# A change to a kernel

A Trainium2 kernel in raw Bass. Each change is traced through the code before it is run; then its result is given, and at the end why.

## The inputs

The reference program's inputs, by name, type and shape:

~~~text
x: float32 [6250, 128]
src: int32 [106250]
dst: int32 [106250]
edge_weight: float32 [106250]
edge_weight1: float32 [106250, 1]
L0_gnn_Wl: float32 [128, 128]
L0_gnn_bl: float32 [128]
L0_gnn_Wr: float32 [128, 128]
L0_gnn_br: float32 [128]
L0_gnn_We: float32 [1, 128]
L0_gnn_att: float32 [128]
L0_gnn_bias_out: float32 [128]
L0_gnn_bn_gamma: float32 [128]
L0_gnn_bn_beta: float32 [128]
L1_gnn_msg_w: float32 [256, 128]
L1_gnn_msg_b: float32 [128]
L1_gnn_msg_g: float32 [128]
L1_gnn_msg_beta: float32 [128]
L1_gnn_upd_w: float32 [256, 128]
L1_gnn_upd_b: float32 [128]
L1_gnn_upd_g: float32 [128]
L1_gnn_upd_beta: float32 [128]
L1_gnn_gate_w: float32 [128, 1]
L1_gnn_gate_b: float32 [1]
~~~

## The kernel

This version passes the check below. Parts that the changes do not touch are left out, as marked.

~~~python
from contextlib import ExitStack
import concourse.bass as bass
from concourse import mybir
F32 = mybir.dt.float32
I32 = mybir.dt.int32
I16 = mybir.dt.int16
BF16 = mybir.dt.bfloat16
ALU = mybir.AluOpType
ACT = mybir.ActivationFunctionType
AX_X = mybir.AxisListType.X
P = 128
N = 6250
D = 128
# ... lines 14 to 44 left out
def gnn_layers(nc, a, out):
    with ExitStack() as ctx:
# ... lines 47 to 88 left out
        msg_w = sb("msg_w", [P, 2, D])
        msg_wc = sb("msg_wc", [P, 2 * D])
        msg_b = sb("msg_b", [P, 2 * D])
# ... lines 92 to 99 left out
        wmean = sb("wmean", [P, 4])
# ... lines 101 to 204 left out
        s_wa = sem("s_wa")
        s_wb = sem("s_wb")
# ... lines 207 to 228 left out
        s_centred = sem("s_centred")
# ... lines 230 to 316 left out
        def ge(eng, s, v):
            if type(v) is not int or v > 0:
# ... lines 319 to 335 left out
        def value(eng, ap, top):
            settle(eng)
            return nc.values_load(ap, engines=[eng.engine], min_val=0, max_val=top,
                                  skip_runtime_bounds_check_because="the list is built within these bounds")
        def load_rec(eng, s, k, u):
            c = value(eng, pair_list[bass.ds(k, 1), 0:1], NCH)
            eng.dma_start(rec[:, u, :].rearrange("p (f t) -> p f t", f=3),
                          rec_rows[bass.ds(c, 1), :, :].rearrange("a f (p t) -> p (a f) t", t=T)).then_inc(s.rec[u], 16)
        def counted(eng, ap, least, most):
            loaded = eng.alloc_register(f"loaded_{nc.next_id()}")
            bounded = eng.alloc_register(f"count_{nc.next_id()}")
            eng.reg_load(loaded, ap)
            eng.reg_alu(bounded, loaded, least, ALU.max)
            eng.free_register(loaded)
            return bass.RuntimeValue.of_register_unchecked(bounded, min_val=least, max_val=most)
        def pair_count(eng):
            return counted(eng, counts[0:1, 0:1], NCH - 3 * U, NCH * WINDOWS) + 2 * U
        def block_count(eng):
            return counted(eng, counts[0:1, 1:2], 1, BLOCKS)
        def all_pairs(eng, slot, last, tail):
            for k in range(U):
                slot(k, k, None)
            with eng.Fori(U, last, U) as k:
                for u in range(U):
                    slot(k + u, u, None)
            for u in range(U + tail):
                slot(last + u, u % U, u - U)
        def there(k, lag, end):
            if end is not None:
                return end - lag < 0
            return type(k) is not int or k - lag >= 0
        fields = [a["src"], a["dst"], a["edge_weight"], a["edge_weight1"].rearrange("e a -> (e a)")]
        def load_field(eng, f):
            to = raw if f < 2 else raw.bitcast(F32)
            v = fields[f]
            for c0, c1 in CHUNK_ROWS:
                eng.dma_start(to[c0:c1, f, :], v[c0 * CH:c1 * CH].rearrange("(c e) -> c e", e=CH)).then_inc(s_edges[f], 16)
            eng.dma_start(to[FULL_CH:FULL_CH + 1, f, 0:REST_E], row_of(v[FULL_CH * CH:E])).then_inc(s_edges[f], 16)
        first_weights = [
            (w_lr[:, 0:D], a["L0_gnn_Wl"]), (w_lr[:, D:2 * D], a["L0_gnn_Wr"]),
            (b_lr[:, 0:D], row_of(a["L0_gnn_bl"]).to_broadcast([P, D])),
            (b_lr[:, D:2 * D], row_of(a["L0_gnn_br"]).to_broadcast([P, D])),
        ]
# ... lines 379 to 384 stand in the diff
            (msg_b[:, D:2 * D], row_of(a["L1_gnn_msg_b"]).to_broadcast([P, D])),
            (msg_g[:, :], row_of(a["L1_gnn_msg_g"]).to_broadcast([P, D])),
            (msg_beta[:, :], row_of(a["L1_gnn_msg_beta"]).to_broadcast([P, D])),
            (upd_w[:, 0:D], a["L1_gnn_upd_w"][0:D, :]), (upd_m[:, :], a["L1_gnn_upd_w"][D:2 * D, :]),
            (upd_w[:, D:D + 1], a["L1_gnn_gate_w"]),
            (upd_b[:, :], row_of(a["L1_gnn_upd_b"]).to_broadcast([P, D])),
            (gate_b[:, :], row_of(a["L1_gnn_gate_b"]).to_broadcast([P, 1])),
# ... lines 392 to 398 stand in the diff
            for q in range(NQ):
                for p0, p1 in NODE_ROWS:
                    sp.dma_start(node_x[p0:p1, q * QT:(q + 1) * QT, :],
                                 node_cols(a["x"], p0, p1, q * QT, (q + 1) * QT)).then_inc(s_x[q], 16)
            sp.wait_ge(s_padded, 1)
            for f in (0, 2, 3):
                load_field(sp, f)
            def store_rows(n, g):
                t0, t1 = GROUPS[g]
                sp.wait_ge(s_row, n * NGX + g + 1)
                for p0, p1 in NODE_ROWS:
                    sp.dma_start(node_cols(src_table[n], p0, p1, t0, t1),
                                 rows[p0:p1, g % 3, 0, 0:t1 - t0, :]).then_inc(s_src_out[g % 3], 16)
                for p0, p1 in NODE_ROWS:
                    sp.dma_start(node_cols(dst_table[n], p0, p1, t0, t1),
                                 rows[p0:p1, g % 3, 1, 0:t1 - t0, :]).then_inc(s_dst_out[g % 3], 16)
            def pair_of(k):
                settle(sp)
                _, (c, b) = nc.values_load_multi_w_load_instructions(
                    pair_list[bass.ds(k, 1), 0:2], engines=[sp.engine], min_val=0, max_val=N,
                    skip_runtime_bounds_check_because="the list is built within these bounds")
                return nc.s_assert_within(c, 0, NCH, skip_runtime_bounds_check_because="the list counts the chunks"), b
            def load_dst(s, k, v, c):
                sp.dma_start(pair_info[:, v, :], pair_list[bass.ds(k, 1), :].to_broadcast([P, 4])).then_inc(s.dst[v], 16)
                sp.dma_start(dstb[0:W, v, :], dst_perm[bass.ds(c, 1), :].to_broadcast([W, CH])).then_inc(s.dst[v], 16)
            def load_window(n, s, v, b):
                sp.dma_start(dwin[0:W, v, :], dst_table[n][bass.ds(b, W), :]).then_inc(s.win[v], 16)
            def load_pair(n, s, k, v):
                c, b = pair_of(k)
                load_dst(s, k, v, c)
                load_window(n, s, v, b)
                return c
            def load_ew(c, v):
                sp.dma_start(oht[W:P, v, :], ew_perm[bass.ds(c, 1), :, :].rearrange("a s e -> (a s) e")).then_inc(gat.ew[v], 16)
            def state_rows(n, b):
                return state0[bass.ds(b, W), :] if n == 0 else state1[bass.ds(b, W), :]
            def width(n):
                return SW if n == 0 else D
            def feed(n, s):
                back = 2 - n
                def slot(k, u, end):
                    v = u % 2
                    w = (u - back) % 2
                    if n == 0 and type(k) is int and k == 2:
# ... lines 443 to 562 left out
        def _(pool):
# ... lines 564 to 589 left out
            def gather_pair(n, s, k, u):
                pool.wait_ge(s.rec[u], turns(s, k, u, U, 16, last))
                table = (a["x"], x1_rows)[n] if type(k) is int and k == 0 else src_table[n]
                for b, (t0, t1) in enumerate(BLK):
                    if type(k) is not int or k >= U:
# ... lines 595 to 614 left out
            for to, v in other_weights:
                pool.dma_start(to, v).then_inc(s_wb, 16)
# ... lines 617 to 630 left out
            def first_slot(k, u, end):
                if type(k) is not int or k > 0:
# ... lines 633 to 640 left out
            def second_slot(k, u, end):
                if type(k) is int and k == 1:
# ... lines 643 to 694 left out
        def _(pe):
            pe.wait_ge(s_ident, 1)
            pe.wait_ge(s_wa, NWA * 16)
# ... lines 698 to 702 left out
            def gat_message(k, u, b):
# ... lines 704 to 714 left out
                if type(k) is int and k == 0:
# ... lines 716 to 791 left out
            pe.wait_ge(s_centred, 1)
            tables(pe, 1, msg_wc)
            msg_bank = banks[0:4]
            def msg_message(k, u, b):
# ... lines 796 to 799 left out
                    pe.wait_ge(s.oh, k + 1)
                    pe.wait_ge(s.split, k + 1)
                ge(pe, s.hg, nth(k - 1, b) + 1)
                ge(pe, s.sq, nth(k - 1, b) + 1)
                if type(k) is int and k == 0:
                    pe.wait_ge(s_row, raw_group(1, b) + 1)
                pe.wait_ge(s.xg[u][b], turns(s, k, u, U, 16 * (t1 - t0), last))
                nc.tensor.matmul(msg_bank[b][:, cols], ident[:, :], xg[:, u, t0 * P:t1 * P], start=True, stop=False,
                                 skip_group_check=True)
                for t in range(t0, t1):
                    j = t - t0
                    for p in range(3):
                        i = nc.tensor.matmul(msg_bank[b][:, j * P:(j + 1) * P], oht[0:W, v, t * P:(t + 1) * P], dws[0:W, v, p, :],
                                             start=False, stop=(t == t1 - 1 and p == 2), skip_group_check=True)
                i.then_inc(s.m, 1)
            def msg_sums(k, u, b):
                s = msg
                t0, t1 = BLK[b]
                pe.wait_ge(s.zr, nth(k, b) + 1)
                if b == 0:
                    pe.wait_ge(s.pm, 2 * k + 2)
                    ge(pe, s.state, k - 1)
                for t in range(t0, t1):
                    j = t - t0
                    i = nc.tensor.matmul(sum_bank[u % 2][0:W, 0:D], pm[:, u % 2, t, 0:W], zr[:, b, j * P:(j + 1) * P],
                                         start=(t == 0), stop=(t == T - 1), skip_group_check=True)
                i.then_inc(s.sum, 1)
            def own_in_bank(g):
                t0, t1 = GROUPS[g]
                ge(pe, s_gain, g - NZ + 1)
                nc.tensor.matmul(z_bank(g)[:, 0:t1 - t0, :], ident[0:PP, 0:PP], node_h[:, t0:t1, :], start=True, stop=False,
                                 skip_group_check=True)
            def msg_slot(k, u, end):
                for b in range(NB):
                    if there(k, 0, end):
                        msg_message(k, u, b)
                    lagged(msg_sums, k, u, b, 3, end)
                    if end == -2 and b < 2:
                        own_in_bank(2 + b)
            def update_own(g):
                t0, t1 = GROUPS[g]
                pe.wait_ge(s_row, NGX + NG)
                ge(pe, s_zh, g - 1)
                for t in range(t0, t1):
                    i = nc.tensor.matmul(rows_ps[g % 2][0:PP, t - t0, 0:D + 1], feat_h[:, t, :], upd_w[:, :], start=True, stop=True)
                i.then_inc(s_u, 1)
            pe.wait_ge(s_wb, NWB * 16)
            pe.wait_ge(s_centred, 2)
            for g in range(NG):
                update_own(g)
                if g in RAW_TURN:
                    raw_turn(pe, 1, RAW_TURN.index(g))
                if g in RAW_PROJECT:
                    raw_project(pe, 1, RAW_PROJECT.index(g), msg_wc)
            pe.wait_ge(s_zh, NG)
            all_pairs(pe, msg_slot, last, 1)
            pe.wait_ge(msg.sq, (last + U) * NB)
            for g in (0, 1):
                own_in_bank(g)
            pe.wait_ge(msg.state, last + U)
            for g in (4, 5):
                own_in_bank(g)
            def turn_msg(g):
                t0, t1 = GROUPS[g]
                pe.wait_ge(s_x[piece_of(t1)], 96)
                ge(pe, s_mt, g - 1)
                for t in range(t0, t1):
                    i = nc.tensor.transpose(turn_ps[g % 2][:, t - t0, 0:PP], msum[0:PP, t, :], ident[0:PP, 0:PP])
                i.then_inc(s_mtr, 1)
            def update(g):
                t0, t1 = GROUPS[g]
                pe.wait_ge(s_mt, g + 1)
                for t in range(t0, t1):
                    i = nc.tensor.matmul(z_bank(g)[:, t - t0, :], mt[:, g % 2, t - t0, 0:PP], upd_m[:, :],
                                         start=False, stop=(t == t1 - 1), skip_group_check=True)
                i.then_inc(s_u, 1)
            turn_msg(0)
            for g in range(NG):
                if g + 1 < NG:
                    turn_msg(g + 1)
                if g >= NZ:
                    own_in_bank(g)
                update(g)
        HALVES = [(0, 2 * QT), (2 * QT, NT)]
        PARTS = [[(0, QT), (QT, 2 * QT), (2 * QT, NT)], HALVES]
        PART0 = [0, len(PARTS[0]) + 1, len(PARTS[0]) + len(PARTS[1]) + 2]
        STAT0 = [0, NT + T]
        def raw_part(n):
            return PART0[n] + len(PARTS[n])
        def part_of(n, g):
            return next(h for h, (t0, t1) in enumerate(PARTS[n]) if GROUPS[g][1] <= t1)
        OUT_PARTS = [(g, min(g + 2, NG)) for g in range(0, NG, 2)]
        def out_part(g):
# ... lines 893 to 901 left out
        def _(act):
            for to, v in first_weights:
                act.dma_start(to, v).then_inc(s_wa, 16)
# ... lines 905 to 986 left out
                ge(act, s.m, nth(k - 2, NB))
                nc.scalar.activation(dws[0:W, v, 0, :], dwin[0:W, v, :], ACT.Copy).then_inc(s.hi, 1)
            def split_mid(s, k, u):
                act.wait_ge(s.res, k + 1)
                nc.scalar.activation(dws[0:W, u % 2, 1, :], dres[0:W, :], ACT.Copy).then_inc(s.mid, 1)
            def gat_low(k, u, b):
                s = gat
                t0, t1 = BLK[b]
                cols = slice(0, (t1 - t0) * P)
                act.wait_ge(s.m, nth(k, b) + 1)
                ge(act, s.act, nth(k, b))
                nc.scalar.activation(m_low[:, cols], m_bank[b % 2][:, cols], ACT.Copy, scale=SLOPE).then_inc(s.low, 1)
            def gat_exp(k, u, b):
                s = gat
                t0, t1 = BLK[b]
                act.wait_ge(s.nloc, k + 1)
                ge(act, s.ptt, nth(k, b) - 1)
                if b == 0:
                    ge(act, s.state, k - 1)
                nc.scalar.activation(prob_wt[0:W, b % 2, 0:(t1 - t0) * P], neg_l[0:W, u % 2, t0 * P:t1 * P], ACT.Exp,
                                     bias=nloc[0:W, u:u + 1], scale=-1.0, accum_out=dens[0:W, u % 2, b:b + 1]).then_inc(s.pt, 1)
            def gat_prob(k, u, b):
                s, c = gat, b % 2
                t0, t1 = BLK[b]
                n = t1 - t0
                act.wait_ge(s.ptt, nth(k, b) + 1)
                ge(act, s.sum, nth(k, b) - 1)
                nc.scalar.activation(prob[:, c, 0:n, 0:W], turn_bank[c].rearrange("p (j w) -> p j w", w=P)[:, 0:n, 0:W],
                                     ACT.Copy).then_inc(s.prob, 1)
            def gat_shift(k, u):
                s = gat
                act.wait_ge(s.sh, 2 * k + 2)
                ge(act, s.state, k)
                nc.scalar.activation(eshift[0:W, :], shift[0:W, :], ACT.Exp).then_inc(s.esh, 1)
            def gat_slot(k, u, end):
                for b in range(NB):
                    if there(k, 0, end):
                        gat_low(k, u, b)
                    if b == 2 and there(k, 2, end):
                        gat_shift(k - 2, (u - 2) % U)
                    lagged(gat_prob, k, u, b, 6, end)
                    if b == 0 and there(k, -1, end):
                        split_high(gat, k + 1, (u + 1) % U)
# ... lines 1030 to 1035 stand in the diff
            def gelu(g):
                t0, t1 = GROUPS[g]
# ... lines 1038 to 1043 stand in the diff
            nc.scalar.activation(bn_s[:, 0:1], bn_mv[:, 1:2], ACT.Sqrt, bias=eps_col[:, :]).then_inc(s_bn_std, 1)
            act.wait_ge(s_scale, 2)
            for g, (t0, t1) in enumerate(GROUPS):
                nc.scalar.activation(feat_y[:, t0:t1, :], feat_y[:, t0:t1, :], ACT.Identity,
                                     bias=bn_s[:, 3:4], scale=bn_s[:, 2:3]).then_inc(s_ys, 1)
            tables_of(1)
            msg_bank = banks[0:4]
            def msg_squares(k, u, b):
                s, c = msg, b % 2
                t0, t1 = BLK[b]
                act.wait_ge(s.hg, nth(k, b) + 1)
                ge(act, s.z, nth(k, b) - 1)
                for j in range(t1 - t0):
                    i = nc.scalar.activation(sq[:, j * P:(j + 1) * P], msg_bank[b][:, j * P:(j + 1) * P], ACT.Square, accum_out=var_e[:, c, j:j + 1])
                i.then_inc(s.sq, 1)
                act.wait_ge(s.sq, nth(k, b) + 1)
                nc.scalar.activation(std_e[:, c, 0:t1 - t0], var_e[:, c, 0:t1 - t0], ACT.Sqrt, bias=eps_col[:, :],
                                     scale=1.0 / D).then_inc(s.std, 1)
            def msg_relu(k, u, b):
                s = msg
                t0, t1 = BLK[b]
                cols = slice(0, (t1 - t0) * P)
                act.wait_ge(s.z, nth(k, b) + 1)
                ge(act, s.sum, nth(k - 1, b) + 1)
                nc.scalar.activation(zr[:, b, cols], xz[:, b % 2, cols], ACT.Relu).then_inc(s.zr, 1)
            BETA_PAIRS = (-4, -3, -2)
            def gated_offset(t):
                i = nc.scalar.activation(gated_beta[:, t, :], upd_beta[0:PP, :], ACT.Copy, scale=gate[:, t:t + 1])
                if t == NT - 1:
                    i.then_inc(s_scaled, 1)
            def msg_slot(k, u, end):
                for b in range(NB):
                    if there(k, 0, end):
                        msg_squares(k, u, b)
                    lagged(msg_relu, k, u, b, 1, end)
                    if b == 0 and there(k, -1, end):
                        split_high(msg, k + 1, (u + 1) % U)
                    if b == 2 and there(k, -1, end):
                        split_mid(msg, k + 1, (u + 1) % U)
                    if end in BETA_PAIRS:
                        n = BETA_PAIRS.index(end) * NB + b
                        for t in range(n * NT // 12, (n + 1) * NT // 12):
                            gated_offset(t)
# ... lines 1087 to 1138 left out
        def _(dve):
            chain = [0]
            def link(i):
                chain[0] += 1
                i.then_inc(s_dve, 1)
                dve.wait_ge(s_dve, chain[0])
            def layer_norm_scale(n, h):
# ... lines 1146 to 1150 left out
                dve.tensor_tensor(la, ve, vo, ALU.add)
                link(dve.tensor_tensor(lb, me, mo, ALU.subtract))
                link(dve.tensor_tensor(lb, lb, lb, ALU.mult))
                link(dve.scalar_tensor_tensor(out=la, in0=lb, scalar=D / 4.0, in1=la, op0=ALU.mult, op1=ALU.add))
                link(dve.tensor_scalar(la, la, 1.0 / D, None, ALU.mult))
                dve.tensor_tensor(nm, me, mo, ALU.add)
                dve.drain().then_inc(s_var, 1)
                dve.wait_ge(s_sqrt, PART0[n] + h + 1)
                link(dve.reciprocal(rs, lb))
                dve.scalar_tensor_tensor(out=nm, in0=nm, scalar=-0.5, in1=rs, op0=ALU.mult, op1=ALU.mult).then_inc(s_norm_scale, 1)
            def row_stats(rows_of, t):
                dve.bn_stats(stats[:, t, :], rows_of[:, t, :]).then_inc(s_stats, 1)
            def add_bias(n, g, bias):
                t0, t1 = GROUPS[g]
                nt = t1 - t0
                if n == 0 and g == 0:
                    dve.wait_ge(s_wa, NWA * 16)
# ... lines 1168 to 1170 left out
                for h in range(2):
                    f = slice(h * D, (h + 1) * D)
                    i = dve.tensor_tensor(rows[0:PP, g % 3, h, 0:nt, :], rows_ps[g % 2][0:PP, 0:nt, f],
                                          bias[0:PP, f].unsqueeze(1).to_broadcast([PP, nt, D]), ALU.add)
                i.then_inc(s_row, 1)
            def raw_scale(n, s):
# ... lines 1177 to 1182 left out
                dve.tensor_tensor(raw_a[:, :], ve, vo, ALU.add)
                link(dve.tensor_tensor(raw_b[:, :], me, mo, ALU.subtract))
                link(dve.tensor_tensor(raw_b[:, :], raw_b[:, :], raw_b[:, :], ALU.mult))
                link(dve.scalar_tensor_tensor(out=raw_a[:, :], in0=raw_b[:, :], scalar=D / 4.0, in1=raw_a[:, :], op0=ALU.mult, op1=ALU.add))
                link(dve.tensor_scalar(raw_a[:, :], raw_a[:, :], 1.0 / D, None, ALU.mult))
                dve.tensor_tensor(raw_nmr[:, :], me, mo, ALU.add)
                dve.drain().then_inc(s_var, 1)
                dve.wait_ge(s_sqrt, raw_part(n) + 1)
                link(dve.reciprocal(raw_rstd[:, :], raw_b[:, :]))
                dve.scalar_tensor_tensor(out=raw_nmr[:, :], in0=raw_nmr[:, :], scalar=-0.5, in1=raw_rstd[:, :], op0=ALU.mult,
                                         op1=ALU.mult).then_inc(s_norm_scale, 1)
            def raw_rows(n, b, bias):
# ... lines 1195 to 1197 left out
                dve.tensor_tensor(xg[:, 0, t0 * P:t1 * P].rearrange("p (j f) -> p j f", f=D),
                                  raw_bank[b][:, 0:nt * P].rearrange("p (j f) -> p j f", f=D),
                                  bias[:, 0:D].unsqueeze(1).to_broadcast([P, nt, D]), ALU.add).then_inc(s_row, 1)
# ... lines 1201 to 1208 left out
            dve.drain().then_inc(s_padded, 1)
            dve.memset(eps_col[:, :], EPS)
            dve.memset(msg_b[:, 0:D], 0.0)
# ... lines 1212 to 1227 left out
            def chunk_spans():
                dve.wait_ge(s_dstf, 1)
                dve.tensor_reduce(cstat[0:NCH, 0:1], dst_f[0:NCH, 0:REST_E], AX_X, ALU.min)
                dve.tensor_reduce(cspan[0:FULL_CH, 3:4], dst_f[0:FULL_CH, REST_E:CH], AX_X, ALU.min)
            def chunk_greatest():
                link(dve.tensor_reduce(cspan[0:NCH, 0:1], dst_f[0:NCH, :], AX_X, ALU.max))
                link(dve.tensor_tensor(cstat[0:FULL_CH, 0:1], cstat[0:FULL_CH, 0:1], cspan[0:FULL_CH, 3:4], ALU.min))
            def chunk_windows():
                sp_, q_, r_ = (cspan[0:NCH, i:i + 1] for i in range(3))
                link(dve.tensor_tensor(sp_, sp_, cstat[0:NCH, 0:1], ALU.subtract))
                link(dve.tensor_scalar(sp_, sp_, 0.0, None, ALU.max))
                link(dve.tensor_scalar(q_, sp_, 1.0 / W, None, ALU.mult))
                link(dve.tensor_copy(cint[0:NCH, :], q_))
                link(dve.tensor_copy(q_, cint[0:NCH, :]))
                link(dve.scalar_tensor_tensor(out=r_, in0=q_, scalar=-float(W), in1=sp_, op0=ALU.mult, op1=ALU.add))
                t_ = cspan[0:NCH, 3:4]
                link(dve.tensor_scalar(t_, r_, float(W), None, ALU.is_ge))
                link(dve.tensor_tensor(q_, q_, t_, ALU.add))
                link(dve.tensor_scalar(t_, r_, 0.0, None, ALU.is_lt))
                link(dve.tensor_tensor(q_, q_, t_, ALU.subtract))
                dve.tensor_scalar(cstat[0:NCH, 1:2], q_, 1.0, None, ALU.add).then_inc(s_cstat, 1)
            def count_pairs():
                dve.wait_ge(s_crow, 1)
                link(dve.tensor_copy(crow[:, :, 0:NCH], banks[7][:, 0:2 * P].rearrange("p (q c) -> p q c", q=2)[:, :, 0:NCH]))
                link(dve.tensor_tensor_scan(ends, crow[:, 1, 0:NCH], zeros_c, 0.0, ALU.add, ALU.add))
                link(dve.tensor_tensor(first, ends, crow[:, 1, 0:NCH], ALU.subtract))
                link(dve.scalar_tensor_tensor(out=first, in0=first, scalar=-float(W), in1=crow[:, 0, 0:NCH], op0=ALU.mult,
                                              op1=ALU.add))
                link(dve.tensor_scalar(pf[0:1, 0:1], ends[0:1, NCH - 1:NCH], -1.0, None, ALU.add))
                link(dve.tensor_copy(pi[0:1, 0:1], pf[0:1, 0:1]))
                link(dve.tensor_scalar(pi[0:1, 0:1], pi[0:1, 0:1], 2, 2, ALU.logical_shift_right, ALU.logical_shift_left))
                link(dve.tensor_scalar(counts[:, 0:1], pi[0:1, 0:1], 2 * U, None, ALU.subtract))
                link(dve.tensor_scalar(pf[0:1, 1:2], pi[0:1, 0:1], U + P - 1.0, None, ALU.add))
                link(dve.tensor_copy(pi[0:1, 1:2], pf[0:1, 1:2]))
                link(dve.tensor_scalar(counts[:, 1:2], pi[0:1, 1:2], 7, None, ALU.logical_shift_right))
                dve.drain().then_inc(s_counts, 1)
                dve.wait_ge(s_iota, 4)
            def rest_of_weights(h):
                ew = raw[0:NCH + 1, 3, :].bitcast(F32).rearrange("c (p t) -> c t p", t=T)
                left = ewl[0:NCH + 1, :].rearrange("c (t p) -> c t p", t=T)
                dve.wait_ge(s_padrow, 3)
                dve.wait_ge(s_edges[3], 48)
                dve.wait_ge(s_ewp, 2 * h + 1)
                if h == 0:
                    dve.tensor_tensor(left, ew, ewp[0:NCH + 1, 0, :].rearrange("c (t p) -> c t p", t=T), ALU.subtract).then_inc(s_ewp, 1)
# ... lines 1273 to 1279 stand in the diff
                dve.tensor_tensor(we_part[:, 2, :], we_row[:, :], we_part[:, 1, :], ALU.subtract).then_inc(s_we, 1)
            def list_block(kb):
                ge(dve, s_blk, kb * 2)
                dve.tensor_scalar(hit, ends, k_col[:, :], None, ALU.is_le, ALU.add, accum_out=lcol[:, 0:1]).then_inc(s_blk1, 1)
                dve.wait_ge(s_blk1, kb * 3 + 1)
                dve.scalar_tensor_tensor(out=hit2, in0=iota_c[:, :], scalar=lcol[:, 0:1], in1=first, op0=ALU.is_equal,
                                         op1=ALU.mult, accum_out=lcol[:, 1:2]).then_inc(s_blk1, 1)
                dve.wait_ge(s_blk1, kb * 3 + 2)
                dve.scalar_tensor_tensor(out=lcol[:, 2:3], in0=k_col[:, :], scalar=float(W), in1=lcol[:, 1:2],
                                         op0=ALU.mult, op1=ALU.add).then_inc(s_blk1, 1)
                dve.wait_ge(s_blk1, kb * 3 + 3)
                dve.tensor_scalar(lcol[:, 3:4], lcol[:, 2:3], float(N), None, ALU.min).then_inc(s_blk2, 1)
                dve.tensor_scalar(k_col[:, :], k_col[:, :], float(P), None, ALU.add).then_inc(s_blk, 1)
                dve.wait_ge(s_blk2, kb + 1)
                ge(dve, s_list, kb * 16)
                dve.tensor_copy(lout[:, 0:1], lcol[:, 0:1])
                dve.tensor_copy(lout[:, 1:2], lcol[:, 3:4])
                dve.tensor_copy(lout[:, 3:4], lcol[:, 3:4])
                dve.tensor_copy(lout[:, 2:3].bitcast(F32), lcol[:, 3:4]).then_inc(s_blk, 1)
                dve.wait_ge(s_blk, kb * 2 + 2)
                settle(dve)
                dve.drain().then_inc(s_blk3, 1)
            last = 0
            tables(0, b_lr, {0: opening, 1: lambda: x_stats(3), 2: later_columns, 3: chunk_spans, 4: chunk_greatest,
                             5: chunk_windows, 7: count_pairs, 8: lambda: list_block(0)})
            raw_scale(0, gat)
            rest_of_weights(0)
            edge_row_parts()
            blocks = block_count(dve)
# ... lines 1309 to 1315 stand in the diff
            link(dve.tensor_reduce(wmean[:, 2:3], msg_b[:, D:2 * D], AX_X, ALU.add))
            link(dve.tensor_scalar(wmean[:, 0:3], wmean[:, 0:3], 1.0 / D, None, ALU.mult))
            for h in range(2):
                link(dve.tensor_scalar(msg_wc[:, h * D:(h + 1) * D], msg_w[:, h, :], wmean[:, h:h + 1], None, ALU.subtract))
            link(dve.tensor_scalar(msg_b[:, D:2 * D], msg_b[:, D:2 * D], wmean[:, 2:3], None, ALU.subtract))
            dve.drain().then_inc(s_centred, 1)
            rest_of_weights(1)
            for b in range(NB):
                raw_rows(0, b, b_lr)
            dve.wait_ge(s_rec, 6 * 16)
            dve.wait_ge(s_dpout, 32)
            dve.wait_ge(s_ews, 32)
            dve.wait_ge(s_list, blocks * 16)
            settle(dve)
            def lagged(stage, k, u, b, lag, end):
                back = -((b - lag) // NB)
                if there(k, back, end):
                    stage(k - back, (u - back) % U, (b - lag) % NB)
            m_bank, logit_bank = banks[0:2], banks[2:4]
            sum_bank = [banks[6], banks[7]]
            def one_hot(s, k, u):
                v = u % 2
                dve.wait_ge(s.dst[v], turns(s, k, v, 2, 32, last))
                dve.tensor_tensor(node_id[:, v:v + 1], iota_p[:, :], pair_info[:, v, 2:3].bitcast(F32), ALU.add).then_inc(s.id, 1)
                dve.wait_ge(s.id, k + 1)
                ge(dve, s.m, nth(k - 2, NB))
                if s is gat:
                    dve.tensor_scalar(oht[0:W, v, :], dstb[0:W, v, :], node_id[0:W, v:v + 1], None, ALU.is_equal, ALU.add,
                                      accum_out=cloc[0:W, u:u + 1]).then_inc(s.oh, 1)
                else:
                    dve.tensor_scalar(oht[0:W, v, :], dstb[0:W, v, :], node_id[0:W, v:v + 1], None, ALU.is_equal).then_inc(s.oh, 1)
            def mask(k, u, b):
                s, v = gat, u % 2
                cols = slice(BLK[b][0] * P, BLK[b][1] * P)
                dve.wait_ge(s.id, k + 1)
                dve.tensor_scalar(nmask[0:W, v, cols], dstb[0:W, v, cols], node_id[0:W, v:v + 1], BIG, ALU.not_equal,
                                  ALU.mult).then_inc(s.mask, 1)
            def split_rest(s, k, u):
                v = u % 2
                dve.wait_ge(s.hi, k + 1)
                ge(dve, s.split, k)
                dve.tensor_tensor(dres[0:W, :], dwin[0:W, v, :], dws[0:W, v, 0, :], ALU.subtract).then_inc(s.res, 1)
            def split_low(s, k, u):
                v = u % 2
                dve.wait_ge(s.mid, k + 1)
                dve.tensor_tensor(dws[0:W, v, 2, :], dres[0:W, :], dws[0:W, v, 1, :], ALU.subtract).then_inc(s.split, 1)
            def gat_leaky(k, u, b):
                s, c = gat, b % 2
                t0, t1 = BLK[b]
                cols = slice(0, (t1 - t0) * P)
                dve.wait_ge(s.low, nth(k, b) + 1)
                ge(dve, s.logit, nth(k, b) - 1)
                dve.tensor_tensor(act_m[:, c, cols], m_bank[c][:, cols], m_low[:, cols], ALU.max).then_inc(s.act, 1)
            def gat_max(k, u, b):
# ... lines 1370 to 1375 left out
                dve.tensor_tensor_reduce(neg_l[0:W, v, t0 * P:t1 * P], logit_bank[b % 2][0:W, 0:(t1 - t0) * P],
                                         nmask[0:W, v, t0 * P:t1 * P], 1.0, BIG, ALU.add, ALU.min,
                                         nlocs[0:W, v, b:b + 1]).then_inc(s.negl, 1)
                if b == NB - 1:
                    dve.wait_ge(s.negl, nth(k, NB))
                    ge(dve, s.state, k - 3)
                    dve.tensor_reduce(nloc[0:W, u:u + 1], nlocs[0:W, v, :], AX_X, ALU.min).then_inc(s.nloc, 1)
            def gat_merge(k, u):
# ... lines 1384 to 1390 left out
                dve.tensor_tensor(st_out[0:W, v, C_CNT:C_CNT + 1], st_in[0:W, v, C_CNT:C_CNT + 1], cloc[0:W, u:u + 1], ALU.add)
                dve.wait_ge(s.nnew, k + 1)
                new = st_out[0:W, v, C_NMAX:C_NMAX + 1]
                dve.tensor_tensor(shift[0:W, 0:1], new, st_in[0:W, v, C_NMAX:C_NMAX + 1], ALU.subtract).then_inc(s.sh, 1)
                dve.tensor_tensor(shift[0:W, 1:2], new, nloc[0:W, u:u + 1], ALU.subtract).then_inc(s.sh, 1)
            def gat_add(k, u):
                s, v = gat, u % 2
                dve.wait_ge(s.sum, nth(k, NB))
                dve.tensor_reduce(den[0:W, v:v + 1], dens[0:W, v, :], AX_X, ALU.add).then_inc(s.part, 1)
                dve.wait_ge(s.esh, k + 1)
                dve.tensor_scalar(part[0:W, 0:D], sum_bank[v][0:W, 0:D], eshift[0:W, 1:2], None, ALU.mult).then_inc(s.part, 1)
                dve.wait_ge(s.part, 3 * k + 2)
                dve.tensor_scalar(part[0:W, D:D + 1], den[0:W, v:v + 1], eshift[0:W, 1:2], None, ALU.mult).then_inc(s.part, 1)
                dve.wait_ge(s.part, 3 * k + 3)
                dve.scalar_tensor_tensor(out=st_out[0:W, v, 0:D + 1], in0=st_in[0:W, v, 0:D + 1], scalar=eshift[0:W, 0:1],
                                         in1=part[0:W, :], op0=ALU.mult, op1=ALU.add)
                dve.drain().then_inc(s.state, 1)
            def gat_slot(k, u, end):
                for b in range(NB):
                    if there(k, 0, end):
                        gat_leaky(k, u, b)
                    lagged(gat_max, k, u, b, 1, end)
                    if b == 1 and there(k, 2, end):
                        gat_merge(k - 2, (u - 2) % U)
                    if there(k, -1, end):
                        if b == 1:
                            split_rest(gat, k + 1, (u + 1) % U)
                            one_hot(gat, k + 1, (u + 1) % U)
                        if b >= 2:
                            mask(k + 1, (u + 1) % U, 2 * b - 4)
                            mask(k + 1, (u + 1) % U, 2 * b - 3)
                        if b == 3:
                            split_low(gat, k + 1, (u + 1) % U)
                    if b == 2 and there(k, 2, end):
                        gat_add(k - 2, (u - 2) % U)
            one_hot(gat, 0, 0)
            for b in range(NB):
                mask(0, 0, b)
            split_rest(gat, 0, 0)
            split_low(gat, 0, 0)
            all_pairs(dve, gat_slot, last, 2)
            def attention(q):
                t0, t1 = PIECES[q]
                dve.wait_ge(s_x[q], 64)
                rows_q = st_all[0:PP, t0:t1, :]
                f = factor[:, t0:t1]
                link(dve.tensor_scalar(f, rows_q[:, :, C_DEN], 1e-16, None, ALU.add))
                link(dve.reciprocal(f, f))
                link(dve.scalar_tensor_tensor(out=f, in0=rows_q[:, :, C_NMAX], scalar=BIG / 10, in1=f, op0=ALU.is_lt, op1=ALU.mult))
                dve.tensor_copy(cnt[:, t0:t1], rows_q[:, :, C_CNT])
                dve.tensor_tensor(rows_q[:, :, 0:D], rows_q[:, :, 0:D], f.unsqueeze(2).to_broadcast([PP, t1 - t0, D]),
                                  ALU.mult).then_inc(s_att, 1)
            def batch_stats(g):
                t0, t1 = GROUPS[g]
                dve.wait_ge(s_gelu, g + 1)
# ... lines 1446 to 1451 stand in the diff
                while done < NG and t_end(done) <= PIECES[q][0]:
                    batch_stats(done)
                    done += 1
            for g in range(done, NG):
                batch_stats(g)
            dve.wait_ge(s_bnst, NG)
            dve.bn_aggr(bn_mv[:, :], bn_st[:, :, :].rearrange("p c s -> p (c s)")).then_inc(s_bn, 1)
            dve.wait_ge(s_bn_std, 1)
            link(dve.reciprocal(bn_s[:, 1:2], bn_s[:, 0:1]))
            dve.tensor_tensor(bn_s[:, 2:3], bn_s[:, 1:2], bn_gamma[:, :], ALU.mult).then_inc(s_scale, 1)
            dve.wait_ge(s_scale, 1)
            link(dve.tensor_tensor(bn_s[:, 1:2], bn_s[:, 2:3], bn_mv[:, 0:1], ALU.mult))
            dve.tensor_tensor(bn_s[:, 3:4], bn_beta[:, :], bn_s[:, 1:2], ALU.subtract).then_inc(s_scale, 1)
            link(dve.tensor_scalar(factor[:, :], cnt[:, :], 1e-8, None, ALU.add))
            link(dve.reciprocal(factor[:, :], factor[:, :]))
            link(dve.scalar_tensor_tensor(out=factor[:, :], in0=cnt[:, :], scalar=0.0, in1=factor[:, :], op0=ALU.is_gt, op1=ALU.mult))
            dve.sem_inc(s_factor, 1)
            def add_x(g):
                t0, t1 = GROUPS[g]
                dve.wait_ge(s_yb, g + 1)
                dve.tensor_tensor(node_x[:, t0:t1, :], turn_ps[g % 2][0:PP, 0:t1 - t0, :], node_x[:, t0:t1, :],
                                  ALU.add).then_inc(s_x1, 1)
            def x1_stats(g):
                t0, t1 = GROUPS[g]
                dve.wait_ge(s_x1, g + 1)
                for t in range(t0, t1):
                    row_stats(node_x, t)
                if t1 == HALVES[0][1]:
                    layer_norm_scale(1, 0)
            add_x(0)
            for g in range(NG):
                if g + 1 < NG:
                    add_x(g + 1)
                x1_stats(g)
            layer_norm_scale(1, 1)
            def update_means():
                dve.tensor_reduce(umean[:, 0:1], upd_w[:, 0:D], AX_X, ALU.add)
                dve.tensor_reduce(umean[:, 1:2], upd_m[:, :], AX_X, ALU.add)
                link(dve.tensor_reduce(umean[:, 2:3], upd_b[:, :], AX_X, ALU.add))
                link(dve.tensor_scalar(umean[:, 0:3], umean[:, 0:3], 1.0 / D, None, ALU.mult))
            def update_centred():
                for q, weights in enumerate((upd_w[:, 0:D], upd_m[:, :], upd_b[:, :])):
                    i = dve.tensor_scalar(weights, weights, umean[:, q:q + 1], None, ALU.subtract)
                i.then_inc(s_centred, 1)
            tables(1, msg_b, {2: update_means, 4: update_centred})
            raw_scale(1, msg)
            def own_part(g):
# ... lines 1499 to 1501 left out
                dve.tensor_scalar(rest[:, t0:t1], gate[:, t0:t1], -1.0, 1.0, ALU.mult, ALU.add).then_inc(s_rest, 1)
                dve.wait_ge(s_rest, g + 1)
                dve.scalar_tensor_tensor(out=node_h[:, t0:t1, :], in0=node_h[:, t0:t1, :], scalar=0.0,
                                         in1=rest[:, t0:t1].unsqueeze(2).to_broadcast([PP, nt, D]), op0=ALU.max,
                                         op1=ALU.mult).then_inc(s_held, 1)
                dve.wait_ge(s_held, 2 * g + 1)
                dve.tensor_tensor(node_x[:, t0:t1, :], node_x[:, t0:t1, :], node_h[:, t0:t1, :], ALU.add).then_inc(s_held, 1)
                dve.wait_ge(s_held, 2 * g + 2)
                dve.tensor_tensor(node_h[:, t0:t1, :], rows_ps[g % 2][0:PP, 0:nt, 0:D],
                                  upd_b[0:PP, :].unsqueeze(1).to_broadcast([PP, nt, D]), ALU.add).then_inc(s_zh, 1)
            dve.wait_ge(s_centred, 2)
            dve.wait_ge(s_x1_out, NG * 32)
            for g in range(NG):
                own_part(g)
                if g in RAW_ROWS:
                    raw_rows(1, RAW_ROWS.index(g), msg_b)
            msg_bank = banks[0:4]
            def msg_relative(k, u):
# ... lines 1520 to 1522 left out
                dve.tensor_scalar(rel[:, v, :], rec[:, u, T:2 * T], pair_info[:, v, 2:3].bitcast(F32), None,
                                  ALU.subtract).then_inc(s.rel, 1)
            PM = [(0, BLK[1][1]), (BLK[1][1], T)]
            def msg_prob(k, u, h):
# ... lines 1527 to 1529 left out
                for t in range(*PM[h]):
                    i = dve.tensor_scalar(pm[:, v, t, 0:W], iota_w[:, :], rel[:, v, t:t + 1], rec[:, u, 2 * T + t:2 * T + t + 1],
                                          ALU.is_equal, ALU.mult)
                i.then_inc(s.pm, 1)
            def msg_scale(k, u, b):
# ... lines 1535 to 1539 left out
                dve.tensor_tensor(hgs[:, c, 0:nt * P].rearrange("p (j f) -> p j f", f=D),
                                  msg_bank[b][:, 0:nt * P].rearrange("p (j f) -> p j f", f=D),
                                  msg_g[:, :].unsqueeze(1).to_broadcast([P, nt, D]), ALU.mult).then_inc(s.hg, 1)
            def msg_norm(k, u, b):
# ... lines 1544 to 1551 left out
                for j in range(nt):
                    i = dve.scalar_tensor_tensor(out=xz[:, c, j * P:(j + 1) * P], in0=hgs[:, c, j * P:(j + 1) * P],
                                                 scalar=rstd_e[:, c, j:j + 1], in1=msg_beta[:, :], op0=ALU.mult, op1=ALU.add)
                i.then_inc(s.z, 1)
            def msg_add(k, u):
# ... lines 1557 to 1560 left out
                dve.scalar_tensor_tensor(out=st_out[0:W, v, 0:D], in0=sum_bank[v][0:W, 0:D], scalar=fac_in[0:W, v:v + 1],
                                         in1=st_in[0:W, v, 0:D], op0=ALU.mult, op1=ALU.add).then_inc(s.state, 1)
# ... lines 1563 to 1587 left out
            def gain(g):
                t0, t1 = GROUPS[g]
                dve.wait_ge(s_squares, g + 1)
                dve.tensor_tensor(msum[0:PP, t0:t1, :], z_bank(g)[:, 0:t1 - t0, :],
                                  upd_g[0:PP, :].unsqueeze(1).to_broadcast([PP, t1 - t0, D]), ALU.mult).then_inc(s_gain, 1)
            def gated_scale(p):
# ... lines 1594 to 1596 left out
                dve.tensor_tensor(nmr[:, t0:t1], rstd[:, t0:t1], gate[:, t0:t1], ALU.mult).then_inc(s_norm_scale, 1)
            def finish(g):
                t0, t1 = GROUPS[g]
                rows_g = msum[0:PP, t0:t1, :]
                if g in SCALED_ACT:
                    dve.wait_ge(s_scaled, SCALED_ACT.index(g) + 2)
                    i = dve.tensor_tensor(rows_g, rows_g, gated_beta[:, t0:t1, :], ALU.add)
                else:
                    dve.wait_ge(s_gain, g + 1)
                    dve.wait_ge(s_norm_scale, PART0[2] + out_part(g) + 1)
                    for t in range(t0, t1):
                        i = dve.scalar_tensor_tensor(out=msum[0:PP, t, :], in0=msum[0:PP, t, :], scalar=nmr[:, t:t + 1],
                                                     in1=gated_beta[:, t, :], op0=ALU.mult, op1=ALU.add)
                i.then_inc(s_offset, 1)
                dve.wait_ge(s_offset, g + 1)
                dve.scalar_tensor_tensor(out=node_x[:, t0:t1, :], in0=rows_g, scalar=0.0, in1=node_x[:, t0:t1, :], op0=ALU.max,
                                         op1=ALU.add).then_inc(s_fin, 1)
# ... lines 1614 to 1644 left out
~~~

## The check

Each version is built for the chip and then run in the instruction-level simulator with its race detector on. The run must end, and the outputs must be finite and agree with the reference within bounds. A version can fail by a data race, a semaphore race, a deadlock, NaN or inf, wrong values, a read of memory that it has not written, or a refusal by the build. The simulator fills memory that was never written with NaN and refuses most reads of bytes that still belong to an earlier tile.

## Change 1, to the kernel above

~~~diff
--- before.py
+++ after.py
@@ -379,6 +379,8 @@
         other_weights = [
             (we_row[:, :], a["L0_gnn_We"].to_broadcast([P, D])),
             (att_col[:, :], col_of(a["L0_gnn_att"])),
+        ]
+        later_weights = [
             (gat_bias[:, :], col_of(a["L0_gnn_bias_out"])),
             (bn_gamma[:, :], col_of(a["L0_gnn_bn_gamma"])), (bn_beta[:, :], col_of(a["L0_gnn_bn_beta"])),
             (msg_w[:, :, :], a["L1_gnn_msg_w"].rearrange("(h k) f -> k h f", h=2)),
@@ -392,7 +394,7 @@
             (upd_g[:, :], row_of(a["L1_gnn_upd_g"]).to_broadcast([P, D])),
             (upd_beta[:, :], row_of(a["L1_gnn_upd_beta"]).to_broadcast([P, D])),
         ]
-        NWA, NWB = len(first_weights), len(other_weights)
+        NWA, NWE, NWB = len(first_weights), len(other_weights), len(other_weights) + len(later_weights)
         @block.sync
         def _(sp):
             sp.dma_start(rec[:, 0, 0:T].bitcast(I32), a["src"][0:CH].rearrange("(p t) -> p t", t=T)).then_inc(gat.rec[0], 16)
@@ -1030,6 +1032,9 @@
                     if b == 2 and there(k, -1, end):
                         split_mid(gat, k + 1, (u + 1) % U)
                     lagged(gat_exp, k, u, b, 4, end)
+                if end is not None and end in (-4, -3):
+                    for to, v in later_weights[0:7] if end == -4 else later_weights[7:]:
+                        act.dma_start(to, v).then_inc(s_wb, 16)
             split_high(gat, 0, 0)
             split_mid(gat, 0, 0)
             all_pairs(act, gat_slot, last, 2)
@@ -1038,6 +1043,7 @@
                 act.wait_ge(s_yt, g + 1)
                 nc.scalar.activation(feat_y[:, t0:t1, :], turn_ps[g % 2][:, 0:t1 - t0, 0:PP], ACT.Gelu,
                                      bias=gat_bias[:, :]).then_inc(s_gelu, 1)
+            act.wait_ge(s_wb, NWB * 16)
             for g in range(NG):
                 gelu(g)
             act.wait_ge(s_bn, 1)
@@ -1273,7 +1279,7 @@
                 else:
                     dve.tensor_tensor(ewp[0:NCH + 1, 2, :], ewl[0:NCH + 1, :], ewp[0:NCH + 1, 1, :], ALU.subtract).then_inc(s_ewp, 1)
             def edge_row_parts():
-                dve.wait_ge(s_wb, NWB * 16)
+                dve.wait_ge(s_wb, NWE * 16)
                 link(dve.tensor_copy(we_part[:, 0, :], we_row[:, :]))
                 link(dve.tensor_tensor(we_row[:, :], we_row[:, :], we_part[:, 0, :], ALU.subtract))
                 link(dve.tensor_copy(we_part[:, 1, :], we_row[:, :]))
@@ -1309,7 +1315,7 @@
             last = pair_count(dve)
             with dve.Fori(1, blocks, 1) as kb:
                 list_block(kb)
-            dve.wait_ge(s_wb, NWB * 16)
+            dve.wait_ge(s_wb, NWE * 16)
             link(dve.memset(natt[:, :], -1.0))
             dve.tensor_scalar(natt[:, :], natt[:, :], att_col[:, :], None, ALU.mult).then_inc(s_natt, 1)
             dve.tensor_reduce(wmean[:, 0:2], msg_w[:, :, :], AX_X, ALU.add)
@@ -1446,6 +1452,7 @@
                 for c in range(t0 // 2, t1 // 2):
                     i = dve.bn_stats(bn_st[:, c, :], feat_y[:, 2 * c:2 * c + 2, :].rearrange("p t n -> p (t n)"))
                 i.then_inc(s_bnst, 1)
+            dve.wait_ge(s_wb, NWB * 16)
             done = 0
             for q in range(NQ):
                 attention(q)
~~~

### Trace

1. The hunks, in order.
   - `other_weights` keeps `we_row` and `att_col`. A new list `later_weights` takes `gat_bias`, `bn_gamma`, `bn_beta`, `msg_w`, `msg_b[:, D:2 * D]`, `msg_g`, `msg_beta`, `upd_w` (twice), `upd_m`, `upd_b`, `gate_b`, `upd_g`, `upd_beta`.
   - `NWE` is new, and `NWB` is the sum of both lengths.
   - ACT's `gat_slot` issues the later DMAs at `end` -4 and -3, on `s_wb`.
   - ACT waits `s_wb >= NWB * 16` before `gelu`.
   - DVE's `edge_row_parts` waits for `NWE * 16`.
   - DVE's wait before `natt` and `wmean` becomes `NWE * 16`.
   - DVE waits `NWB * 16` before `attention`.

2. Counts. `other_weights` has 2 entries and `later_weights` has 14, so NWE = 2 and NWB = 16. The thresholds are 32 and 256. `[0:7]` and `[7:]` cover all 14 entries once each. Pool adds 2 × 16 = 32 and ACT adds 14 × 16 = 224, total 256. The full waits can be met if ACT reaches both slots.

3. Does ACT reach both ends? `all_pairs` runs `for u in range(U + tail)` with `end = u - U`. `count_pairs` rounds by shifts of 2 and `BETA_PAIRS` begins at -4, which fits U = 4. Then the ends are -4, -3, -2, -1, 0, 1 for tail 2. In the first trips and in the `Fori` body `end` is None and the new guard skips. Each batch is issued once, after the four-block loop of its slot. ACT's own `NWB` wait comes after its `all_pairs`, and the DMAs need nothing from that wait. No cycle appears here.

4. `edge_row_parts` reads only `we_row`, the first entry of the early list. Could the 32 be met by a later DMA instead? ACT's late slots need `act.wait_ge(s.nloc, k + 1)`, and DVE increments `nloc` only in `gat_max`, in `all_pairs` after both NWE waits in DVE program order. Only Pool's two DMAs can have counted by then. Since 32 is the full sum of two increments of 16, both have landed, as the Trainium skill requires for DMA completion. That closes.

5. The second NWE wait covers more than `att_col`. The lines after it are:
   `dve.tensor_scalar(natt[:, :], natt[:, :], att_col[:, :], ...)`, which is covered;
   `dve.tensor_reduce(wmean[:, 0:2], msg_w[:, :, :], AX_X, ALU.add)`;
   `link(dve.tensor_reduce(wmean[:, 2:3], msg_b[:, D:2 * D], AX_X, ALU.add))`.
   Who has written `msg_w` by then? Its printed producer is the DMA in `later_weights`, entry 3, issued by ACT at `end == -4`. `msg_b[:, D:2 * D]` is entry 4 of the same batch. The earlier `dve.memset(msg_b[:, 0:D], 0.0)` covers only the other half.

6. Could those DMAs run before the reductions on some schedule? At `end == -4` ACT has run slots 0 to last. Slot 1 already contains `gat_exp` for pair 0 (lag 4), which waits for `s.nloc >= 1`. DVE makes that increment only after the `wmean` lines, `dve.drain().then_inc(s_centred, 1)` and `one_hot(gat, 0, 0)`. So the write always comes after the read. The `msg_w` bytes have not been written when DVE reads them, on every schedule.

7. Is it a race rather than an unwritten read? DVE's links, the drain and the later `s.nloc` increment order the reads before ACT issues the DMA. The chain also covers the centring writes to `msg_b[:, D:2 * D]`. The accesses are ordered, in the wrong direction. The finding is an unwritten read.

8. Consequences further on. `msg_wc` is computed from the unfilled `msg_w`, and PE takes it in `tables(pe, 1, msg_wc)`. PE's `s_centred >= 1` is satisfied by the early drain and protects nothing here. `msg_b[:, D:2 * D]` would be centred first and then overwritten by the raw bias, so it would also be uncentred. These come later than step 5.

9. Remaining places. `gelu` reads `gat_bias` after ACT's new 256 wait. `bn_gamma` and `bn_beta` are read after DVE's new 256 wait. `upd_w`, `upd_m` and `upd_b` are first read in printed code by `update_means`, after that same wait, and by PE after `pe.wait_ge(s_wb, NWB * 16)`. `msg_g` and `msg_beta` are read in the second layer, after it too. Plain, uncast DMAs from ACT are legal HWDGE transfers, and no new space is used. Left-out lines are not judged.

10. Weighing. The certain and earliest fault is DVE's reduction of `msg_w`, followed at once by `msg_b[:, D:2 * D]`, under a wait of 32 that no longer includes their loads. NaN in the second layer and the overwritten bias would only follow. The forecast is a stop on a read of never-written memory.

Verdict before the run: it reads memory that it has not written, or goes out of bounds (chance of passing: 2 in 100).

### Result

The version read memory that it had not written, or went out of bounds.

~~~text
RuntimeError: Attempt to read data for sbuf tensor msg_w (id: 27) accessed memory that's uninitialized
~~~

## Trying a fix

Step 5 found it: the message's `msg_w` is the source of `wmean[:, 0:2]`, reduced after a wait for 32, which counts only `we_row` and `att_col`. Its load and that of `msg_b[:, D:2 * D]` must be counted early, so both move into `other_weights`.

~~~diff
--- before.py
+++ after.py
@@ -380,10 +380,10 @@
             (we_row[:, :], a["L0_gnn_We"].to_broadcast([P, D])),
             (att_col[:, :], col_of(a["L0_gnn_att"])),
+            (msg_w[:, :, :], a["L1_gnn_msg_w"].rearrange("(h k) f -> k h f", h=2)),
+            (msg_b[:, D:2 * D], row_of(a["L1_gnn_msg_b"]).to_broadcast([P, D])),
         ]
         later_weights = [
             (gat_bias[:, :], col_of(a["L0_gnn_bias_out"])),
             (bn_gamma[:, :], col_of(a["L0_gnn_bn_gamma"])), (bn_beta[:, :], col_of(a["L0_gnn_bn_beta"])),
-            (msg_w[:, :, :], a["L1_gnn_msg_w"].rearrange("(h k) f -> k h f", h=2)),
-            (msg_b[:, D:2 * D], row_of(a["L1_gnn_msg_b"]).to_broadcast([P, D])),
             (msg_g[:, :], row_of(a["L1_gnn_msg_g"]).to_broadcast([P, D])),
             (msg_beta[:, :], row_of(a["L1_gnn_msg_beta"]).to_broadcast([P, D])),
~~~

`NWE` becomes 4 and `later_weights` keeps 12, so DVE waits for 64 before both reductions and the total stays 256. The slices issue 7 and 5 loads. ACT's loads stay ordered after DVE's early waits through `s.nloc`, so they cannot fill the 64. The remaining risk is a left-out reader of a late weight, or a left-out wait for `NWB` ahead of ACT's last slots; neither shows in printed lines. Chance of passing: 83 in 100.

The patched version stopped with an error in the simulator.

~~~text
RuntimeError: Attempt to update semaphore #116 s_wb but it's being used by a software dma
~~~

### A second try, on top of the first

The run no longer stops at `msg_w`, so the first cause is not contradicted; a second fault now shows. The message names semaphore #116, `s_wb`, used by a software DMA. Pool starts the early loads with `.then_inc(s_wb, 16)`. The Trainium skill's page on DMA says that Pool's transfers are software-generated and ACT's hardware-generated. The change's line `act.dma_start(to, v).then_inc(s_wb, 16)` puts ACT's 12 late loads on that same semaphore, and the simulator refuses the mix. ACT's loads need a semaphore of their own, counted to 192. The three printed waits for all weights, on PE, ACT and DVE, must move to it, because `s_wb` now ends at 64. Issuing from Pool instead would give up the change's placement on ACT.

~~~diff
--- before.py
+++ after.py
@@ -205,4 +205,5 @@
         s_wa = sem("s_wa")
         s_wb = sem("s_wb")
+        s_late = sem("s_late")
         s_zrow = sem("s_zrow")
         s_padrow = sem("s_padrow")
@@ -395,5 +396,6 @@
             (upd_beta[:, :], row_of(a["L1_gnn_upd_beta"]).to_broadcast([P, D])),
         ]
-        NWA, NWE, NWB = len(first_weights), len(other_weights), len(other_weights) + len(later_weights)
+        NWA, NWL = len(first_weights), len(later_weights)
+        NWE = NWB = len(other_weights)
         @block.sync
         def _(sp):
@@ -846,5 +848,5 @@
                     i = nc.tensor.matmul(rows_ps[g % 2][0:PP, t - t0, 0:D + 1], feat_h[:, t, :], upd_w[:, :], start=True, stop=True)
                 i.then_inc(s_u, 1)
-            pe.wait_ge(s_wb, NWB * 16)
+            pe.wait_ge(s_late, NWL * 16)
             pe.wait_ge(s_centred, 2)
             for g in range(NG):
@@ -1035,5 +1037,5 @@
                 if end is not None and end in (-4, -3):
                     for to, v in later_weights[0:7] if end == -4 else later_weights[7:]:
-                        act.dma_start(to, v).then_inc(s_wb, 16)
+                        act.dma_start(to, v).then_inc(s_late, 16)
             split_high(gat, 0, 0)
             split_mid(gat, 0, 0)
@@ -1044,5 +1046,5 @@
                 nc.scalar.activation(feat_y[:, t0:t1, :], turn_ps[g % 2][:, 0:t1 - t0, 0:PP], ACT.Gelu,
                                      bias=gat_bias[:, :]).then_inc(s_gelu, 1)
-            act.wait_ge(s_wb, NWB * 16)
+            act.wait_ge(s_late, NWL * 16)
             for g in range(NG):
                 gelu(g)
@@ -1453,5 +1455,5 @@
                     i = dve.bn_stats(bn_st[:, c, :], feat_y[:, 2 * c:2 * c + 2, :].rearrange("p t n -> p (t n)"))
                 i.then_inc(s_bnst, 1)
-            dve.wait_ge(s_wb, NWB * 16)
+            dve.wait_ge(s_late, NWL * 16)
             done = 0
             for q in range(NQ):
~~~

Pool alone now raises `s_wb`, to 4 × 16 = 64, and ACT alone raises `s_late`, to 12 × 16 = 192. Each printed wait is reachable and covers the loads read after it. `NWB` is kept equal to `NWE`, so a left-out wait on `s_wb` would still be met, though it would no longer cover a late weight. One more semaphore is used. A left-out early reader remains the main risk. Chance of passing: 82 in 100.

The patched version passed the check.

The run confirms that the reductions now follow their loads and that a separate semaphore for ACT's loads is accepted; the patched version was not run on a chip. The patch cures both faults. It gives up part of the change: 2 of the 14 deferred loads return to Pool's early list, and 12 stay late. Keeping `NWB` equal to `NWE` guards against waits in left-out lines, which is a guess that no run tested alone.

## Why change 1 failed

The deciding rule for the first fault is the simulator's refusal of unwritten reads. Before the change, Pool issued all 16 loads and DVE's wait for 256 covered them. A chip would be harmed too (not run): by the code's order no load has been issued when DVE reads. The second rule comes from the second message: in the simulator, a semaphore that a software DMA uses may not also count hardware ones. In the first try DVE's wait for 64 comes before ACT's first late load, so Pool's loads had landed by then and the mix was refused all the same. What a chip does with the mix was not run.

The trace in hindsight. The forecast was right. Step 5 decided it, by asking who writes `msg_w` under the lowered wait of 32, and step 6 showed that the order holds on every schedule.

Step 2 added Pool's 32 and ACT's 224 on `s_wb` and held that the full waits could be met if ACT reached both slots. The first try's run shows otherwise: the simulator refuses the mix. Step 9 found ACT's transfers legal but did not ask which semaphore they count on.

Step 3 took U = 4 from the shift by 2 and `BETA_PAIRS`; its definition is left out. Step 6 relied on ACT's `lagged`, also left out.

The second fault of step 8, `msg_b[:, D:2 * D]` centred and then overwritten by the raw bias, was not reached by the run. The patched version does not have it, since that load is counted in the wait for 64 ahead of the centring.

To carry over. When loads are taken out of a list and a wait is lowered to match, go through every read that the old wait covered, here among others `msg_w` and `msg_b[:, D:2 * D]` below `att_col`, and find the load that now precedes each. When loads move from Pool to ACT, check also that the semaphore they count on is not one that Pool's loads count on, even if those have landed.
